# Vision tower: patch embedding, gated chunked attention and expert-mixed feed-forward network

A Trainium2 kernel in raw Bass, and a series of changes to it. Each change is traced through the code, then its result is given.

The kernel processes four images in 25 token steps of 128 as one instruction program per engine, ordered by semaphores. In the attention part every engine except sync runs `body(j, par)` for `j` from -2 to 26, and its stages work on steps `j + 2` (`LE`) down to `j - 2` (`LH`); iterations 4 to 21 run in `Fori` with two bodies per pass, and the others are unrolled. In the feed-forward part each image has seven units, six groups of four steps and one single step, numbered `u = b * UNITS + g`; the vector engine mixes expert weights into `w1T` and `w2T`, the tensor engine multiplies, the scalar and vector engines apply bias and ReLU, GpSimd forms `y`, and the sync engine stores it. `need` emits a wait for a positive integer or for any register value, and emits nothing for an integer that is zero or negative.

## The inputs

The reference program's inputs, by name, type and shape:

~~~text
x: float32 [4, 3, 224, 224]
L0_tok_W: float32 [128, 48]
L0_tok_b: float32 [128]
L0_tok_cls: float32 [1, 1, 128]
L0_attn_Wq: float32 [128, 128]
L0_attn_bq: float32 [128]
L0_attn_Wk: float32 [128, 128]
L0_attn_bk: float32 [128]
L0_attn_Wv: float32 [128, 128]
L0_attn_bv: float32 [128]
L0_attn_Wa: float32 [1, 128]
L0_attn_ba: float32 [1]
L0_attn_Wb: float32 [1, 128]
L0_attn_bb: float32 [1]
L0_attn_cwq: float32 [128, 1, 4]
L0_attn_cbq: float32 [128]
L0_attn_cwk: float32 [128, 1, 4]
L0_attn_cbk: float32 [128]
L0_attn_cwv: float32 [128, 1, 4]
L0_attn_cbv: float32 [128]
L0_attn_norm_w: float32 [128]
L0_attn_Wg: float32 [128, 128]
L0_attn_bg: float32 [128]
L0_attn_Wo: float32 [128, 128]
L0_attn_bo: float32 [128]
L0_ffn_gfc1_w: float32 [128, 128]
L0_ffn_gfc1_b: float32 [128]
L0_ffn_gfc2_w: float32 [8, 128]
L0_ffn_gfc2_b: float32 [8]
L0_ffn_W1: float32 [512, 128]
L0_ffn_b1: float32 [512]
L0_ffn_W2: float32 [128, 512]
L0_ffn_b2: float32 [128]
L0_ffn_ln_g: float32 [128]
L0_ffn_ln_b: float32 [128]
L0_ffn_tv_W1: float32 [8, 512, 128]
L0_ffn_tv_b1: float32 [8, 512]
L0_ffn_tv_W2: float32 [8, 128, 512]
L0_ffn_tv_b2: float32 [8, 128]
L0_ffn_tv_ln_g: float32 [8, 128]
L0_ffn_tv_ln_b: float32 [8, 128]
~~~

## The kernel

This version passes the check below. Parts that the changes do not touch are left out, as marked.

~~~python
import concourse.bass as bass
from concourse import mybir
from contextlib import ExitStack
F32 = mybir.dt.float32
BF16 = mybir.dt.bfloat16
ALU = mybir.AluOpType
ACT = mybir.ActivationFunctionType
AX = mybir.AxisListType
NB = 4
IMG, PATCH = 224, 4
GRID = IMG // PATCH
TOK = GRID * GRID + 1
D = 128
C = 128
STEPS = -(-TOK // C)
LAST = TOK - C * (STEPS - 1)
PIX = 3 * PATCH * PATCH
KX = PIX + 3
TAPS = 4
HIST = TAPS - 1
LEVELS = 7
EPS = 1e-5
F = 512
FB = F // D
NE = 8
LN_MERGE = 0.03
GROUP = 4
GROUPS = STEPS // GROUP
UNITS = GROUPS + 1
def need(engine, semaphore, value):
    if not isinstance(value, int) or value > 0:
        engine.wait_ge(semaphore, value)
def apart(engine):
    engine.nop(nofuse=True)
def vit_tower(nc, x, tok_WT, tok_b, tok_cls, WqT, bq, WkT, bk, WvT, bv, WaT, ba, WbT, bb, cwqT, cbq, cwkT, cbk,
# ... lines 36 to 38 left out
    with ctx:
        def sb(name, shape, dt=F32):
            return ctx.enter_context(nc.sbuf_tensor(name, shape, dt))
        def sem(name):
            return ctx.enter_context(nc.semaphore(name))
# ... lines 44 to 55 left out
        SA = sb("SA", [D, 516])
        SB = sb("SB", [D, 512])
# ... lines 58 to 66 left out
        def tile(n, *shape):
            at = offset[0]
            offset[0] += n
            t = work[:, at:at + n]
            if len(shape) == 2:
                return t.rearrange("p (a c) -> p a c", a=shape[0])
            if len(shape) == 3:
                return t.rearrange("p (a b c) -> p a b c", a=shape[0], b=shape[1])
            return t
        xt = [tile(NB * C, NB, C) for _ in range(2)]
        XW = HIST + C
# ... lines 78 to 90 left out
        Y = tile(NB * C, NB, C)
        X = [tile(NB * C, NB, C) for _ in range(2)]
# ... lines 93 to 132 left out
        bank = [ctx.enter_context(nc.psum_tensor(f"bank{i}", [D, 512], F32)) for i in range(8)]
        blk_ps, Y_ps, X_ps, small_ps = bank[0], bank[1], bank[2], bank[7]
        def by4(t):
            return t[:, :].rearrange("p (b c) -> p b c", b=NB)
# ... lines 137 to 179 left out
        kvg_ps = sem("kvg_ps")
        kvg_ready = sem("kvg_ready")
        logit_ps = sem("logit_ps")
        logit_ready = sem("logit_ready")
# ... lines 184 to 212 left out
        gs_ready = sem("gs_ready")
        gate_ready = sem("gate_ready")
        blk_ps_done = sem("blk_ps_done")
        blk_ready = sem("blk_ready")
# ... lines 217 to 233 left out
        oscale_ready = sem("oscale_ready")
        og_ready = sem("og_ready")
        ogT_ps = sem("ogT_ps")
        ogT_ready = sem("ogT_ready")
# ... lines 238 to 240 left out
        mv2_ready = sem("mv2_ready")
        var2e_ready = sem("var2e_ready")
        rstd2_ready = sem("rstd2_ready")
        hn_ready = sem("hn_ready")
        hnT_ps = sem("hnT_ps")
        hnT_ready = sem("hnT_ready")
        gf_ps = sem("gf_ps")
        relu_ready = sem("relu_ready")
        gate_summed = sem("gate_summed")
        ln2_kept = sem("ln2_kept")
        def half(t, b, k, second):
            m = 1 << k
            if b is None:
                return t.rearrange("p b (n h m) -> p b n h m", h=2, m=m)[:, :, :, second, :]
            return t[:, b, :].rearrange("p (n h m) -> p n h m", h=2, m=m)[:, :, second, :]
        def on(j, lag):
            return not isinstance(j, int) or 0 <= j + lag < STEPS
        first, last = -2, STEPS + 1
        LOOP = (4, STEPS - 3)
        assert (LOOP[1] - LOOP[0]) % 2 == 0
        def iterations(engine, body):
            for j in range(first, LOOP[0]):
                body(j, j % 2)
            with engine.Fori(LOOP[0], LOOP[1] - 1, 2) as j:
                body(j, 0)
                body(j + 1, 1)
            for j in range(LOOP[1], last + 1):
                body(j, j % 2)
        DVE_PRO = 18
        LE, LF, LI, LC, LH = 2, 1, 0, -1, -2
        block = ctx.enter_context(nc.Block())
        def row1(v):
            return v.rearrange("(a n) -> a n", a=1)
        def col1(v):
            return v.rearrange("(p a) -> p a", a=1)
        weights_early = [
            (We[0:PIX, :], tok_WT[:, :]), (We[PIX:PIX + 1, :], row1(tok_b)),
# ... lines 278 to 287 left out
        W_IN = 16 * len(weights_early)
        ffn = make_ffn(nc, ctx, sb, sem, work, locals())
        @block.sync
        def _(sp):
            sp.wait_ge(We_zero, 1)
            for dst, src in weights_early:
                sp.dma_start(dst, src).then_inc(w_in, 16)
            ffn["sync"](sp)
        @block.scalar
        def _(act):
            act.wait_ge(x_const, 2)
            for b in range(NB):
                act.dma_start(xc[0:PIX, b, 1:TOK], x[:, b, :]).then_inc(x_in, 16)
            def body(j, par):
                p = 1 - par
                if on(j, LF):
                    s = j + LF
# ... lines 305 to 308 left out
                def inverse_out(k):
                    if not on(j, LI):
                        return
                    s = j + LI
                    if k < LEVELS - 1:
                        act.wait_ge(Yps_done, 6 * s + k + 1)
                        need(act, blk_ps_done, LEVELS * s + k)
                        if k == 0:
                            nc.scalar.copy(Y, by4(Y_ps)).then_inc(Y_ready, 1)
                        else:
                            nc.scalar.copy(half(Y, None, k, 0), half(by4(Y_ps), None, k, 0)).then_inc(Y_ready, 1)
                    act.wait_ge(Xps_done, LEVELS * s + k + 1)
                    if k == 0:
                        need(act, z_ps, s - 1)
                        nc.scalar.copy(X[par], by4(X_ps)).then_inc(X_ready, 1)
                    else:
                        nc.scalar.copy(half(X[par], None, k, 1), half(by4(X_ps), None, k, 1)).then_inc(X_ready, 1)
                def kvg_out(b):
                    if on(j, LF):
                        s = j + LF
                        act.wait_ge(kvg_ps, NB * s + b + 1)
                        if b == 0:
                            need(act, gate_ready, s - 1)
                            need(act, kd_ready, s - 1)
                            need(act, vt_ready, s - 1)
                        nc.scalar.activation(kvg[p][:, b, :], bank[4 - b % 2][:, 0:384], ACT.Silu).then_inc(kvg_ready, 1)
                inverse_out(0)
                if on(j, LH):
# ... lines 337 to 389 left out
                inverse_out(6)
            iterations(act, body)
            ffn["scalar"](act)
        @block.gpsimd
        def _(pool):
# ... lines 395 to 437 left out
            nc.gpsimd.affine_select(out=xc[32:KX, :, 0:1], in_=xc[32:KX, :, 0:1], pattern=[[0, NB], [0, 1]], compare_op=ALU.is_ge,
                                    fill=0.0, base=-(PIX + 1 - 32), channel_multiplier=1)
            nc.gpsimd.affine_select(out=xc[32:KX, :, 1:TOK], in_=xc[32:KX, :, 1:TOK], pattern=[[0, NB], [0, TOK - 1]],
                                    compare_op=ALU.is_ge, fill=0.0, base=PIX + 1 - 32, channel_multiplier=-1).then_inc(x_const, 1)
            pool.wait_ge(pro_dve, DVE_PRO)
            pool.wait_ge(x_in, 16 * NB)
            def body(j, par):
                p = 1 - par
                if on(j, LF):
                    s = j + LF
                    if not isinstance(s, int) or s > 0:
                        pool.wait_ge(xs_ready, s)
                        need(pool, q_ps, s - 1)
                        need(pool, xs_shifted, s - 1)
                        apart(pool)
                        nc.gpsimd.tensor_copy(xs[p][0:KX, :, 0:HIST], xs[1 - p][0:KX, :, C:XW]).then_inc(hist_ready, 1)
                    else:
                        nc.gpsimd.memset(xs[p][0:KX, :, 0:HIST], 0.0).then_inc(hist_ready, 1)
                if on(j, LF):
                    s = j + LF
                    pool.wait_ge(logit_ready, s + 1)
                    need(pool, expo1_ready, s)
                    nc.gpsimd.tensor_tensor(expo[:, :], euler[:, :], logit[:, :], ALU.pow).then_inc(expo_ready, 1)
                    pool.wait_ge(kvg_ready, NB * (s + 1))
                    need(pool, ssk_ready, s)
                    nc.gpsimd.tensor_tensor(sq, kvg[p][:, :, 0:D], kvg[p][:, :, 0:D], ALU.mult).then_inc(sqk_ready, 1)
                if on(j, LC):
                    s = j + LC
                    pool.wait_ge(o_ready, s + 1)
                    need(pool, so2_ready, s)
                    nc.gpsimd.tensor_tensor(sq_o, o, o, ALU.mult).then_inc(sqo_ready, 1)
                if on(j, LE):
                    s = j + LE
                    need(pool, xs_ready, s - 1)
                    need(pool, h0_ps, s - 1)
                    apart(pool)
                    nc.gpsimd.tensor_copy(xt[par][0:KX, :, :], xc[:, :, bass.ds(s * C, C)]).then_inc(xt_ready, 1)
                if on(j, LF):
                    s = j + LF
# ... lines 477 to 482 left out
                if on(j, LC):
                    s = j + LC
                    pool.wait_ge(ovar_ready, s + 1)
                    need(pool, og_ready, s)
                    nc.gpsimd.tensor_tensor(oscale[:, :], ovar[:, :], half_neg[:, :], ALU.pow).then_inc(oscale_ready, 1)
                if on(j, LF):
# ... lines 489 to 495 left out
                if on(j, LE):
                    s = j + LE
                    pool.wait_ge(mv1_ready, s + 1)
                    need(pool, rstd1_ready, s)
                    apart(pool)
                    nc.gpsimd.tensor_scalar(var1e[:, :], mv1[:, :, 1], EPS, None, ALU.add).then_inc(var1e_ready, 1)
                    pool.wait_ge(var1e_ready, s + 1)
                    need(pool, rmask_done, s)
                    nc.gpsimd.tensor_tensor(rstd1[:, :], var1e[:, :], half_neg[:, :], ALU.pow).then_inc(rstd1_ready, 1)
                    pool.wait_ge(rstd1_ready, s + 1)
                    need(pool, rb_ps, s)
                    nc.gpsimd.tensor_tensor(rmat, mask_x[:, :].unsqueeze(1).broadcast_to([D, NB, KX]),
                                            rstd1[:, :].unsqueeze(2).broadcast_to([D, NB, KX]), ALU.mult).then_inc(rmask_done, 1)
                    pool.wait_ge(rmask_done, s + 1)
                    nc.gpsimd.tensor_tensor(rmat, rmat, mask_1[:, :].unsqueeze(1).broadcast_to([D, NB, KX]),
                                            ALU.add).then_inc(rmat_ready, 1)
                    pool.wait_ge(h0_kept, s + 1)
                    h = h1buf[:, :, bass.ds(s, 1), :].rearrange("p b s c -> p b (s c)")
                    apart(pool)
                    nc.gpsimd.tensor_tensor(h, h, bo_rows[:, :].unsqueeze(1).broadcast_to([D, NB, D]),
                                            ALU.add).then_inc(h0_biased, 1)
                if on(j, LI):
                    s = j + LI
                    pool.wait_ge(kvg_ready, NB * (s + 1))
                    need(pool, og_ready, s)
                    apart(pool)
                    nc.gpsimd.tensor_copy(gate_kept, kvg[par][:, :, 2 * D:3 * D]).then_inc(gate_ready, 1)
                if on(j, LH):
                    s = j + LH
                    pool.wait_ge(relu_ready, s + 1)
                    need(pool, gate_summed, s)
                    n = LAST if isinstance(s, int) and s == STEPS - 1 else C
                    nc.gpsimd.tensor_tensor(gate_sum[:, :, 0:n], gate_sum[:, :, 0:n], relu_h[:, :, 0:n],
                                            ALU.add).then_inc(gate_summed, 1)
                if on(j, LC):
                    s = j + LC
                    pool.wait_ge(mv2_ready, s + 1)
                    need(pool, rstd2_ready, s)
                    apart(pool)
                    nc.gpsimd.tensor_scalar(var2e[:, :], mv2[:, :, 1], EPS, None, ALU.add).then_inc(var2e_ready, 1)
                    pool.wait_ge(var2e_ready, s + 1)
                    need(pool, ln2_kept, s)
                    nc.gpsimd.tensor_tensor(rstd2[:, :], var2e[:, :], half_neg[:, :], ALU.pow).then_inc(rstd2_ready, 1)
            iterations(pool, body)
            ffn["gpsimd"](pool)
        @block.vector
        def _(dve):
            done = [0]
            def step_done(ins):
                done[0] += 1
                ins.then_inc(pro_dve, 1)
                dve.wait_ge(pro_dve, done[0])
            nc.vector.memset(We[:, :], 0.0).then_inc(We_zero, 1)
            nc.vector.memset(xc[32:KX, :, 0:TOK], 1.0)
            nc.vector.memset(xc[0:32, :, 0:1], 0.0)
            nc.vector.memset(xc[0:KX, :, TOK:STEPS * C], 0.0).then_inc(x_const, 1)
            dve.wait_ge(w_in, W_IN)
            step_done(nc.vector.tensor_reduce(wsum[0:KX, :], We[0:KX, :], AX.X, ALU.add))
            step_done(nc.vector.tensor_scalar(wmean[0:KX, :], wsum[0:KX, :], 1.0 / D, None, ALU.mult))
            step_done(nc.vector.memset(Wc, 0.0))
            step_done(nc.vector.tensor_scalar(Wc[0:KX, :], We[0:KX, :], wmean[0:KX, :], None, ALU.subtract))
            step_done(nc.vector.tensor_scalar(Wo_T[:, :], nat[:, 0, :], nw_col, None, ALU.mult))
            step_done(nc.vector.tensor_copy(gfc1_T[:, :], nat[:, 1, :]))
            step_done(nc.vector.memset(WcT, 0.0))
# ... lines 560 to 581 left out
            assert done[0] == DVE_PRO
            def body(j, par):
                p = 1 - par
                if on(j, LF):
                    s = j + LF
# ... lines 587 to 592 left out
                def new_blocks(k):
                    if not on(j, LI):
                        return
                    s = j + LI
                    dve.wait_ge(blk_ps_done, LEVELS * s + k + 1)
                    need(dve, Xps_done, LEVELS * (s - 1) + k + 1)
                    src = blk_ps[:, 0:NB * 64].rearrange("p (b c) -> p b c", b=NB)
                    m = 1 << k
                    nc.vector.tensor_tensor(half(newblk[k], None, k, 0), src.rearrange("p b (n m) -> p b n m", m=m),
                                            masks[:, k, :].unsqueeze(1).broadcast_to([D, NB, 64]).rearrange("p b (n m) -> p b n m", m=m),
                                            ALU.mult).then_inc(blk_ready, 1)
# ... lines 604 to 616 left out
                if on(j, LF):
                    s = j + LF
                    dve.wait_ge(expo_ready, s + 1)
                    need(dve, ab_ready, s)
                    nc.vector.tensor_scalar(expo1[:, :], expo[:, :], 1.0, None, ALU.add).then_inc(expo1_ready, 1)
                    dve.wait_ge(expo1_ready, s + 1)
                    need(dve, g_ps, s)
                    nc.vector.reciprocal(ab[:, :], expo1[:, :]).then_inc(ab_ready, 1)
                new_blocks(3)
                if on(j, LC):
                    s = j + LC
                    dve.wait_ge(pz_ps, s + 1)
                    dve.wait_ge(QMs_ready, s + 1)
                    need(dve, og_ready, s)
                    need(dve, sqo_ready, s)
                    nc.vector.tensor_tensor(o, by4(bank[6]), QMs, ALU.add).then_inc(o_ready, 1)
# ... lines 633 to 637 left out
                if on(j, LF):
# ... lines 639 to 642 left out
                    need(dve, vmean_ready, s)
                    nc.vector.tensor_reduce(vsum[:, :], kvg[p][:, :, D:2 * D], AX.X, ALU.add).then_inc(vsum_ready, 1)
                    dve.wait_ge(ssk_ready, s + 1)
                    need(dve, rk2_ready, s)
                    need(dve, knorm_ready, s)
                    nc.vector.tensor_scalar(kn2[:, :], ssk[:, :], 1e-24, None, ALU.max).then_inc(kn2_ready, 1)
                    dve.wait_ge(vsum_ready, s + 1)
                    need(dve, vt_ready, s)
                    nc.vector.tensor_scalar(vmean[:, :], vsum[:, :], 1.0 / D, None, ALU.mult).then_inc(vmean_ready, 1)
                    dve.wait_ge(kn2_ready, s + 1)
                    nc.vector.reciprocal(rk2[:, :], kn2[:, :]).then_inc(rk2_ready, 1)
# ... lines 654 to 690 left out
                if on(j, LC):
                    s = j + LC
                    dve.wait_ge(oscale_ready, s + 1)
                    dve.wait_ge(gate_ready, s + 1)
                    need(dve, ogT_ps, s)
                    for b in range(NB):
                        ins = nc.vector.scalar_tensor_tensor(og[:, b, :], o[:, b, :], oscale[:, b:b + 1], gate_kept[:, b, :],
                                                             ALU.mult, ALU.mult)
                    ins.then_inc(og_ready, 1)
                if on(j, LF):
                    s = j + LF
# ... lines 702 to 760 left out
        def _(pe):
# ... lines 762 to 776 left out
            def body(j, par):
                p = 1 - par
                F_, I_, C_, H_, E_ = on(j, LF), on(j, LI), on(j, LC), on(j, LH), on(j, LE)
                s1, s0, c, h, e = j + LF, j + LI, j + LC, j + LH, j + LE
                def level_blocks(k):
                    if not I_:
                        return
                    if k == 0:
                        pe.wait_ge(B_ready, s0 + 1)
                    else:
                        pe.wait_ge(Y_ready, 6 * s0 + k)
                    need(pe, blk_ready, LEVELS * s0 + k)
                    for b in range(NB):
                        rhs = half(ident4, 0, k, 0) if k == 0 else half(Y, b, k, 0)
                        ins = mm(blk_ps[:, b * 64:(b + 1) * 64], Bm[par][:, b, :], rhs, start=True, stop=True)
                    ins.then_inc(blk_ps_done, 1)
# ... lines 793 to 812 left out
                def kvg_rows(b):
                    t = bank[4 - b % 2]
                    mm(t[:, 0:384], xs[p][:, b, HIST:XW], SA[:, 0:384], start=True, stop=False)
                    mm(t[:, 0:256], xs[p][:, b, 1:1 + C], SB[:, 0:256], start=False, stop=True).then_inc(kvg_ps, 1)
# ... lines 817 to 851 left out
                if F_:
                    pe.wait_ge(kvg_ready, NB * s1 + 1)
                    kvg_rows(2)
                    pe.wait_ge(kvg_ready, NB * s1 + 2)
                    kvg_rows(3)
                    need(pe, gs_ready, s1)
# ... lines 858 to 883 left out
                if F_:
                    pe.wait_ge(kvg_ready, NB * s1 + 3)
                    mm(bank[4][:, :], SA[:, 384:512], xs[p][:, :, HIST:XW], start=True, stop=False)
                    mm(bank[4][:, :], SB[:, 384:512], xs[p][:, :, 1:1 + C], start=False, stop=True).then_inc(q_ps, 1)
                level_blocks(4)
                if F_:
                    pe.wait_ge(kvg_ready, NB * s1 + 4)
                    for b in range(NB):
                        ins = tr(by4(bank[3])[:, b, :], kvg[p][:, b, 0:D], ident[:, :])
# ... lines 893 to 926 left out
                if C_:
                    pe.wait_ge(og_ready, c + 1)
                    for b in range(NB):
                        ins = tr(by4(bank[6])[:, b, :], og[:, b, :], ident[:, :])
# ... lines 931 to 939 left out
                if C_:
# ... lines 941 to 944 left out
                    ins.then_inc(wo_ps, 1)
            iterations(pe, body)
            ffn["tensor"](pe)
def make_ffn(nc, ctx, sb, sem, work, A):
# ... lines 949 to 953 left out
    def tile(*shape):
        n = 1
        for k in shape:
            n *= k
        t = work[:, at[0]:at[0] + n]
        at[0] += n
        if len(shape) == 2:
            t = t.rearrange("p (a c) -> p a c", a=shape[0])
        if len(shape) == 3:
            t = t.rearrange("p (a b c) -> p a b c", a=shape[0], b=shape[1])
        return t
    tv1 = tile(NE, FB, D)
    tv2 = tile(NE, FB, D)
    w1nat = tile(FB, D)
    w2nat = tile(FB, D)
    w1T = [tile(FB, D) for _ in range(2)]
    w2T = [tile(FB, D) for _ in range(2)]
    tvb2 = tile(NE, D)
    b2mix = tile(NB, D)
    tvlg = tile(NE, D)
    tvlb = tile(NE, D)
    lng = tile(D)
    lnb = tile(D)
    lns = tile(2, D)
    ghT = tile(GROUP, C)
    hid = [tile(GROUP * C) for _ in range(FB)]
    fhn = tile(GROUP, D)
    fhnb = tile(GROUP, D)
    res = tile(GROUP, D)
    nrm = tile(GROUP, D)
    y = [tile(GROUP, D) for _ in range(2)]
    assert at[0] <= 27648 - NB * D, at[0]
    tvb1 = sb("tvb1", [D, NE, FB])
    b1nat = sb("b1nat", [D, FB])
    b1mix = sb("b1mix", [D, NB, FB])
    gh = sb("gh", [D, NB])
    ghm = sb("ghm", [D, NB])
    gfc2T = sb("gfc2T", [D, NE])
    gfc2b = sb("gfc2b", [D, NE])
    g_all = sb("g_all", [D, NB, NE])
    fst = sb("fst", [D, GROUP, 6])
    fmv = sb("fmv", [D, GROUP, 2])
    fve = sb("fve", [D, GROUP])
    frs = sb("frs", [D, GROUP])
    half_neg = A["half_neg"]
    fw_in = sem("fw_in")
# ... lines 1000 to 1003 left out
    chain = sem("chain")
    mix_step = sem("mix_step")
    bias_ready = sem("bias_ready")
    fhn_ready = sem("fhn_ready")
# ... lines 1008 to 1021 left out
    y2 = sem("y2")
    y_ready = sem("y_ready")
    y_out = [sem("y_out0"), sem("y_out1")]
    def row(v):
        return v.partition_broadcast(D)
    loads = [
        (gfc2T[:, :], A["gfc2_wT"][:, :]), (gfc2b[:, :], row(A["gfc2_b"])),
        (w1nat.rearrange("p a c -> p (a c)"), W1[:, :]), (w2nat, W2.rearrange("(a p) d -> p a d", p=D)),
        (b1nat[:, :], b1[:, :]), (tvb1[:, :, :], tv_b1[:, :, :]),
        (tvb2.rearrange("p a c -> p (a c)"), row(tv_b2.rearrange("e d -> (e d)"))),
        (tvlg.rearrange("p a c -> p (a c)"), row(A["tv_ln_g"].rearrange("e d -> (e d)"))),
        (tvlb.rearrange("p a c -> p (a c)"), row(A["tv_ln_b"].rearrange("e d -> (e d)"))),
        (lns[:, 0, :], row(A["ln_g"])), (lns[:, 1, :], row(A["ln_b"])),
    ]
    loads += [(b2mix[:, b, :], row(b2)) for b in range(NB)]
    loads += [(tv1[:, e].rearrange("p a c -> p (a c)"), tv_W1[e]) for e in range(NE)]
    loads += [(tv2[:, e], tv_W2[e].rearrange("(a p) d -> p a d", p=D)) for e in range(NE)]
    LOADED = 16 * len(loads)
    def units(engine, body, image_start=None):
        for b in range(NB):
            if image_start is not None:
                image_start(b)
            start = 0
            if b == 0:
                body(0, 0, 0, 0, GROUP)
                body(0, 1, 1, 1, GROUP)
                start = 2
            with engine.Fori(start, GROUPS - 1, 2) as g:
                body(b, g, b * UNITS + g, b % 2, GROUP)
                body(b, g + 1, b * UNITS + g + 1, 1 - b % 2, GROUP)
            body(b, GROUPS, b * UNITS + GROUPS, (b * UNITS + GROUPS) % 2, 1)
    def sync(sp):
        sp.wait_ge(A["gate_summed"], STEPS)
        sp.wait_ge(A["hn_ready"], STEPS)
        for dst, src in loads:
            sp.dma_start(dst, src).then_inc(fw_in, 16)
        def body(b, g, u, par, n):
            sp.wait_ge(y_ready, u + 1)
            if n == GROUP:
                dst = out[b, bass.ds(g * (GROUP * C), GROUP * C), :].rearrange("(t p) d -> p t d", p=C)
                sp.dma_start(dst, y[par][:, :, :]).then_inc(y_out[par], 16)
            else:
                sp.dma_start(out[b, (STEPS - 1) * C:TOK, :], y[par][0:LAST, 0, :]).then_inc(y_out[par], 16)
        units(sp, body)
        sp.wait_ge(y_out[0], 16 * (NB * UNITS // 2))
        sp.wait_ge(y_out[1], 16 * (NB * UNITS // 2))
    def vector(dve):
        count = [0]
        def link(ins):
            count[0] += 1
            ins.then_inc(chain, 1)
            dve.wait_ge(chain, count[0])
        def mix(b):
            for e in range(NE):
                if e:
                    dve.wait_ge(mix_step, 2 * NE * b + 2 * e)
                elif b >= 2:
                    dve.wait_ge(out_ps, UNITS * (b - 1))
                nc.vector.scalar_tensor_tensor(w1T[b % 2], tv1[:, e], g_all[:, b, e:e + 1], w1T[b % 2] if e else w1nat, ALU.mult, ALU.add).then_inc(mix_step, 1)
                nc.vector.scalar_tensor_tensor(w2T[b % 2], tv2[:, e], g_all[:, b, e:e + 1], w2T[b % 2] if e else w2nat, ALU.mult, ALU.add).then_inc(mix_step, 1)
        dve.wait_ge(A["gate_summed"], STEPS)
        nc.vector.tensor_reduce(gh[:, :], gate_sum, AX.X, ALU.add).then_inc(gh_sum, 1)
        dve.wait_ge(gh_sum, 1)
        nc.vector.tensor_scalar(ghm[:, :], gh[:, :], 1.0 / TOK, None, ALU.mult).then_inc(gh_ready, 1)
        dve.wait_ge(g_ps2, 1)
        dve.wait_ge(fw_in, LOADED)
        nc.vector.tensor_tensor(g_all[:, :, :], bank[0][:, 0:NB * NE].rearrange("p (b e) -> p b e", b=NB),
                                gfc2b[:, :].unsqueeze(1).broadcast_to([D, NB, NE]), ALU.add).then_inc(g_ready, 1)
        dve.wait_ge(g_ready, 1)
        mix(0)
        for e in range(NE):
            for b in range(NB):
                nc.vector.scalar_tensor_tensor(b1mix[:, b, :], tvb1[:, e, :], g_all[:, b, e:e + 1], b1mix[:, b, :] if e else b1nat[:, :], ALU.mult, ALU.add)
                ins = nc.vector.scalar_tensor_tensor(b2mix[:, b, :], tvb2[:, e, :], g_all[:, b, e:e + 1], b2mix[:, b, :], ALU.mult, ALU.add)
            link(ins)
        for dst, src, base in ((lng, tvlg, lns[:, 0, :]), (lnb, tvlb, lns[:, 1, :])):
            link(nc.vector.tensor_reduce(dst, src.rearrange("p e d -> p d e"), AX.X, ALU.add))
            link(nc.vector.scalar_tensor_tensor(dst, base, -float(NE), dst, ALU.mult, ALU.add))
            link(nc.vector.scalar_tensor_tensor(dst, dst, LN_MERGE, base, ALU.mult, ALU.add))
        nc.vector.memset(fst[:, :, :], 0.0).then_inc(bias_ready, 1)
        def normed(b, g, u, n):
            need(dve, fhT_ps, u)
            need(dve, fhnb_ready, u)
            for t in range(n):
                s = g * GROUP + t
                st = ln2[:, bass.ds(s, 1), b, :].rearrange("p s m -> p (s m)")
                ins = nc.vector.tensor_scalar(fhn[:, t, :], h1buf[:, b, bass.ds(s, 1), :].rearrange("p s c -> p (s c)"),
                                              st[:, 0:1], st[:, 1:2], ALU.subtract, ALU.mult)
            ins.then_inc(fhn_ready, 1)
        def body(b, g, u, par, n):
            normed(b, g, u, n)
            for i, f in enumerate((1, 3)):
                dve.wait_ge(hid_ps, FB * u + f + 1)
                nc.vector.tensor_scalar(hid[f][:, 0:n * C], bank[f % 2][:, 0:n * C], b1mix[:, b, f:f + 1], 0.0, ALU.add, ALU.max).then_inc(hid_dve, 1)
            dve.wait_ge(out_ps, u + 1)
            dve.wait_ge(fhnb_ready, u + 1)
            nc.vector.tensor_tensor(res[:, 0:n, :], by4(bank[2])[:, 0:n, :], fhnb[:, 0:n, :], ALU.add).then_inc(res_ready, 1)
            dve.wait_ge(res_ready, u + 1)
            apart(dve)
            for t in range(n):
                ins = nc.vector.bn_stats(fst[:, t, :], res[:, t, :])
            ins.then_inc(fst_done, 1)
            dve.wait_ge(fst_done, u + 1)
            apart(dve)
            for t in range(n):
                ins = nc.vector.bn_aggr(fmv[:, t, :], fst[:, t, :])
            ins.then_inc(fmv_ready, 1)
            dve.wait_ge(frs_ready, u + 1)
            need(dve, y1, u)
            for t in range(n):
                ins = nc.vector.tensor_scalar(nrm[:, t, :], res[:, t, :], fmv[:, t, 0:1], frs[:, t:t + 1], ALU.subtract, ALU.mult)
            ins.then_inc(nrm_ready, 1)
        units(dve, body, lambda b: mix(b + 1) if b + 1 < NB else None)
    def scalar(act):
        def body(b, g, u, par, n):
            act.wait_ge(fhT_ps, u + 1)
            need(act, hid_ps, FB * u)
            nc.scalar.copy(ghT[:, 0:n, :], by4(bank[3])[:, 0:n, :]).then_inc(fhT_ready, 1)
            for i, f in enumerate((0, 2)):
                act.wait_ge(hid_ps, FB * u + f + 1)
                nc.scalar.activation(hid[f][:, 0:n * C], bank[f % 2][:, 0:n * C], ACT.Relu, bias=b1mix[:, b, f:f + 1]).then_inc(hid_act, 1)
        act.wait_ge(bias_ready, 1)
        units(act, body)
    def gpsimd(pool):
        pool.wait_ge(bias_ready, 1)
        def body(b, g, u, par, n):
            pool.wait_ge(fhn_ready, u + 1)
            need(pool, res_ready, u)
            nc.gpsimd.tensor_tensor(fhnb[:, 0:n, :], fhn[:, 0:n, :], b2mix[:, b, :].unsqueeze(1).broadcast_to([D, n, D]), ALU.add).then_inc(fhnb_ready, 1)
            pool.wait_ge(fmv_ready, u + 1)
            apart(pool)
            nc.gpsimd.tensor_scalar(fve[:, 0:n], fmv[:, 0:n, 1], EPS, None, ALU.add).then_inc(fve_ready, 1)
            pool.wait_ge(fve_ready, u + 1)
            need(pool, nrm_ready, u)
            nc.gpsimd.tensor_tensor(frs[:, 0:n], fve[:, 0:n], half_neg[:, 0:n], ALU.pow).then_inc(frs_ready, 1)
            pool.wait_ge(nrm_ready, u + 1)
            need(pool, y_out[par], (u - par) * 8)
            nc.gpsimd.tensor_tensor(y[par][:, 0:n, :], nrm[:, 0:n, :], lng.unsqueeze(1).broadcast_to([D, n, D]), ALU.mult).then_inc(y1, 1)
            pool.wait_ge(y1, u + 1)
            nc.gpsimd.tensor_tensor(y[par][:, 0:n, :], y[par][:, 0:n, :], lnb.unsqueeze(1).broadcast_to([D, n, D]), ALU.add).then_inc(y2, 1)
            pool.wait_ge(y2, u + 1)
            apart(pool)
            nc.gpsimd.tensor_tensor(y[par][:, 0:n, :], y[par][:, 0:n, :], h1buf[:, b, bass.ds(g * GROUP, n), :], ALU.add).then_inc(y_ready, 1)
        units(pool, body)
    def tensor(pe):
        mm, tr = nc.tensor.matmul, nc.tensor.transpose
        pe.wait_ge(gh_ready, 1)
        pe.wait_ge(fw_in, LOADED)
        for b in range(NB):
            ins = mm(bank[0][:, b * NE:(b + 1) * NE], ghm[:, b:b + 1].broadcast_to([D, D]), gfc2T[:, :], start=True, stop=True)
        ins.then_inc(g_ps2, 1)
        def to_cols(u, n):
            pe.wait_ge(fhn_ready, u + 1)
            need(pe, fhT_ready, u)
            for t in range(n):
                ins = tr(by4(bank[3])[:, t, :], fhn[:, t, :], ident[:, :])
            ins.then_inc(fhT_ps, 1)
        def body(b, g, u, par, n):
            to_cols(u, n)
            pe.wait_ge(fhT_ready, u + 1)
            w1, w2 = w1T[b % 2], w2T[b % 2]
            def hidden(f):
                if f == 0:
                    need(pe, hid_act, 2 * u)
                elif f == 1:
                    need(pe, hid_dve, 2 * u)
                elif f == 2:
                    pe.wait_ge(hid_act, 2 * u + 1)
                else:
                    pe.wait_ge(hid_dve, 2 * u + 1)
                mm(bank[f % 2][:, 0:n * C], w1[:, f, :], ghT[:, 0:n, :].rearrange("p t c -> p (t c)"), start=True, stop=True).then_inc(hid_ps, 1)
            def project(f):
                pe.wait_ge((hid_act, hid_dve)[f % 2], 2 * u + f // 2 + 1)
                if f == 0:
                    need(pe, res_ready, u)
                for t in range(n):
                    ins = mm(by4(bank[2])[:, t, :], hid[f][:, t * C:(t + 1) * C], w2[:, f, :], start=(f == 0 and t == 0),
                             stop=(f == FB - 1), skip_group_check=True)
                if f == FB - 1:
                    ins.then_inc(out_ps, 1)
            hidden(0)
            hidden(1)
            hidden(2)
            project(0)
            hidden(3)
            project(1)
            project(2)
            project(3)
        units(pe, body, lambda b: pe.wait_ge(mix_step, 2 * NE * (b + 1)))
    return {"sync": sync, "vector": vector, "scalar": scalar, "gpsimd": gpsimd, "tensor": tensor}
_INS = ['x'] + ['L0_tok_' + n for n in ('W', 'b', 'cls')] + ['L0_attn_' + n for n in (
    'Wq', 'bq', 'Wk', 'bk', 'Wv', 'bv', 'Wa', 'ba', 'Wb', 'bb', 'cwq', 'cbq', 'cwk', 'cbk', 'cwv', 'cbv', 'norm_w',
    'Wg', 'bg', 'Wo', 'bo')] + ['L0_ffn_' + n for n in (
        'gfc1_w', 'gfc1_b', 'gfc2_w', 'gfc2_b', 'W1', 'b1', 'W2', 'b2', 'ln_g', 'ln_b', 'tv_W1', 'tv_b1', 'tv_W2',
        'tv_b2', 'tv_ln_g', 'tv_ln_b')]
_TRANSPOSED = ['L0_tok_W'] + ['L0_attn_' + n for n in ('Wq', 'Wk', 'Wv', 'Wa', 'Wb', 'Wg', 'Wo')] + [
    'L0_ffn_gfc1_w', 'L0_ffn_gfc2_w', 'L0_ffn_W1', 'L0_ffn_W2']
def kernel(**inputs):
    import numpy as _np
    import concourse.bacc as _bacc
    from concourse import mybir as _mybir
    from concourse.bass_utils import run_bass_kernel_spmd as _run
    nc = _bacc.Bacc("TRN2", target_bir_lowering=False, num_devices=1)
    arrays, args = {}, []
    for name in _INS:
        a = _np.asarray(inputs[name])
        if name == 'x':
# ... lines 1229 to 1237 left out
        elif name == 'L0_ffn_tv_b1':
            a = a.reshape(NE, FB, D).transpose(2, 0, 1)
        a = _np.ascontiguousarray(a)
        arrays[f"in_{name}_dram"] = a
        args.append(nc.dram_tensor(f"in_{name}_dram", a.shape, _mybir.dt.from_np(a.dtype), kind="ExternalInput").ap())
    args.append(nc.dram_tensor("out_0_dram", (NB, TOK, D), _mybir.dt.float32, kind="ExternalOutput").ap())
# ... lines 1244 to 1247 left out
~~~

## The check

Each version is built for the chip and then run in the instruction-level simulator with its race detector on. The run must end, and the outputs must be finite and agree with the reference within bounds. A version can fail by a data race (a PSUM bank conflict among them), a semaphore race, a deadlock, NaN or inf, wrong values, a read of memory that it has not written, or a refusal by the build. The simulator fills memory that was never written with NaN and refuses most reads of bytes that still belong to an earlier tile.

## Change 1, to the kernel above

~~~diff
--- before.py
+++ after.py
@@ -256,7 +256,7 @@
         def on(j, lag):
             return not isinstance(j, int) or 0 <= j + lag < STEPS
         first, last = -2, STEPS + 1
-        LOOP = (4, STEPS - 3)
+        LOOP = (2, STEPS - 3)
         assert (LOOP[1] - LOOP[0]) % 2 == 0
         def iterations(engine, body):
             for j in range(first, LOOP[0]):
@@ -453,6 +453,12 @@
                         nc.gpsimd.tensor_copy(xs[p][0:KX, :, 0:HIST], xs[1 - p][0:KX, :, C:XW]).then_inc(hist_ready, 1)
                     else:
                         nc.gpsimd.memset(xs[p][0:KX, :, 0:HIST], 0.0).then_inc(hist_ready, 1)
+                if on(j, LI):
+                    s = j + LI
+                    pool.wait_ge(kvg_ready, NB * (s + 1))
+                    need(pool, og_ready, s)
+                    apart(pool)
+                    nc.gpsimd.tensor_copy(gate_kept, kvg[par][:, :, 2 * D:3 * D]).then_inc(gate_ready, 1)
                 if on(j, LF):
                     s = j + LF
                     pool.wait_ge(logit_ready, s + 1)
@@ -514,12 +520,6 @@
                     apart(pool)
                     nc.gpsimd.tensor_tensor(h, h, bo_rows[:, :].unsqueeze(1).broadcast_to([D, NB, D]),
                                             ALU.add).then_inc(h0_biased, 1)
-                if on(j, LI):
-                    s = j + LI
-                    pool.wait_ge(kvg_ready, NB * (s + 1))
-                    need(pool, og_ready, s)
-                    apart(pool)
-                    nc.gpsimd.tensor_copy(gate_kept, kvg[par][:, :, 2 * D:3 * D]).then_inc(gate_ready, 1)
                 if on(j, LH):
                     s = j + LH
                     pool.wait_ge(relu_ready, s + 1)
@@ -1131,7 +1131,13 @@
             for t in range(n):
                 ins = nc.vector.tensor_scalar(nrm[:, t, :], res[:, t, :], fmv[:, t, 0:1], frs[:, t:t + 1], ALU.subtract, ALU.mult)
             ins.then_inc(nrm_ready, 1)
-        units(dve, body, lambda b: mix(b + 1) if b + 1 < NB else None)
+        for b in range(NB):
+            if b + 1 < NB:
+                mix(b + 1)
+            with dve.Fori(0, GROUPS - 1, 2) as g:
+                body(b, g, b * UNITS + g, b % 2, GROUP)
+                body(b, g + 1, b * UNITS + g + 1, 1 - b % 2, GROUP)
+            body(b, GROUPS, b * UNITS + GROUPS, 0, 1)
     def scalar(act):
         def body(b, g, u, par, n):
             act.wait_ge(fhT_ps, u + 1)
@@ -1141,7 +1147,11 @@
                 act.wait_ge(hid_ps, FB * u + f + 1)
                 nc.scalar.activation(hid[f][:, 0:n * C], bank[f % 2][:, 0:n * C], ACT.Relu, bias=b1mix[:, b, f:f + 1]).then_inc(hid_act, 1)
         act.wait_ge(bias_ready, 1)
-        units(act, body)
+        for b in range(NB):
+            with act.Fori(0, GROUPS - 1, 2) as g:
+                body(b, g, b * UNITS + g, b % 2, GROUP)
+                body(b, g + 1, b * UNITS + g + 1, 1 - b % 2, GROUP)
+            body(b, GROUPS, b * UNITS + GROUPS, 0, 1)
     def gpsimd(pool):
         pool.wait_ge(bias_ready, 1)
         def body(b, g, u, par, n):
@@ -1155,7 +1165,7 @@
             need(pool, nrm_ready, u)
             nc.gpsimd.tensor_tensor(frs[:, 0:n], fve[:, 0:n], half_neg[:, 0:n], ALU.pow).then_inc(frs_ready, 1)
             pool.wait_ge(nrm_ready, u + 1)
-            need(pool, y_out[par], (u - par) * 8)
+            need(pool, y_out[par], (u - par) * 8 if isinstance(u, int) else (u - par) * 8)
             nc.gpsimd.tensor_tensor(y[par][:, 0:n, :], nrm[:, 0:n, :], lng.unsqueeze(1).broadcast_to([D, n, D]), ALU.mult).then_inc(y1, 1)
             pool.wait_ge(y1, u + 1)
             nc.gpsimd.tensor_tensor(y[par][:, 0:n, :], y[par][:, 0:n, :], lnb.unsqueeze(1).broadcast_to([D, n, D]), ALU.add).then_inc(y2, 1)
~~~

The `gate_kept` copy moves ahead of the `expo` work in the GpSimd body, `LOOP` starts at 2, and the vector and scalar FFN loops run unpeeled from unit 0. Two things are to be checked: whether the copy's `og_ready` wait can be met without any later instruction of the same GpSimd body, and whether every `need` threshold stays valid in the first pass of each longer loop.

The moved block has `s = j + LI`, which is `j`. At `j = 0` `need(pool, og_ready, s)` gets the integer 0 and emits nothing. At `j = 1` it waits for `og_ready` to be 1. That count comes from `ins.then_inc(og_ready, 1)` for step 0, which the vector engine also runs at `j = 1`, because `LC` is -1.

Before that instruction the vector body has `dve.wait_ge(expo_ready, s + 1)` with `s = 2`, so it needs 3. GpSimd issued `expo` for steps 0 and 1 at `j = -1` and `j = 0`, which makes 2. The `expo` of step 2 now stands behind the copy, and so does the `oscale_ready` increment that `og` needs. GpSimd waits for `og`, the vector engine waits for `expo`, and neither instruction stream can advance.

In the longer loops `need(pool, gate_summed, s)` at `j = 2`, and the waits on `fhT_ps`, `fhnb_ready`, `y1` and `hid_ps` at `u = 0`, ask for 0 and hold. The loops are never entered, since `j = 1` is unrolled before them and deadlocks.

Verdict: it deadlocks.

Result: the version deadlocked.

~~~text
DeadlockException: Deadlock detected!
simulate(): machine quiescent with 40 timeline(s) still parked — deadlock:
  Core 0: DVE waits for PL, PL waits for DVE.
  The program has branches, so an instruction said to be still to come may never run.
  Core 0: DVE is stuck at I-2182 (EventSemaphore, just before kernel.py:621): expo_ready (Sem126) is 2 and must be >= 3. PL I-1226 (TensorTensor, kernel.py:466) would add 1, but comes 3 
~~~

## Change 2, to the kernel above

~~~diff
--- before.py
+++ after.py
@@ -1207,7 +1207,12 @@
             project(1)
             project(2)
             project(3)
-        units(pe, body, lambda b: pe.wait_ge(mix_step, 2 * NE * (b + 1)))
+        for b in range(NB):
+            pe.wait_ge(mix_step, 2 * NE * (b + 1))
+            with pe.Fori(0, GROUPS - 1, 2) as g:
+                body(b, g, b * UNITS + g, b % 2, GROUP)
+                body(b, g + 1, b * UNITS + g + 1, 1 - b % 2, GROUP)
+            body(b, GROUPS, b * UNITS + GROUPS, 0, 1)
     return {"sync": sync, "vector": vector, "scalar": scalar, "gpsimd": gpsimd, "tensor": tensor}
 _INS = ['x'] + ['L0_tok_' + n for n in ('W', 'b', 'cls')] + ['L0_attn_' + n for n in (
     'Wq', 'bq', 'Wk', 'bk', 'Wv', 'bv', 'Wa', 'ba', 'Wb', 'bb', 'cwq', 'cbq', 'cwk', 'cbk', 'cwv', 'cbv', 'norm_w',
~~~

The tensor engine's FFN part replaces the `units` call by its own loops, which run every image's groups, the first image's included, from 0 inside `Fori`. Two things are to be checked: whether the `need` waits on `fhT_ready`, `hid_act`, `hid_dve` and `res_ready` pass at once when `u` is zero at run time, and whether each image's `mix_step` wait still precedes its first use of `w1T` and `w2T`.

With `b = 0` and `g = 0` in a register, `u` is a register value, so `need` emits real waits. Their thresholds are `u` for `fhT_ready`, `2 * u` for `hid_act`, `2 * u` for `hid_dve` and `u` for `res_ready`, all 0. A semaphore at 0 satisfies each. At `u = 1` they are 1, 2, 2 and 1, the same numbers that the peeled integer call used. `Fori(0, GROUPS - 1, 2)` visits 0, 2 and 4, so the order is units 0 to 5 and then 6, seven per image, and `out_ps` still reaches 28.

`mix(b)` makes 2 increments for each of 8 experts, 16 per image. `pe.wait_ge(mix_step, 2 * NE * (b + 1))` asks for 16, 32, 48 and 64, and it stands directly before each image's `Fori`. The first reads of `w1T[b % 2]` and `w2T[b % 2]` are in `hidden(0)` and `project(0)`, both after that wait. The literal 0 for `par` in the last unit selects nothing, because this `body` never reads `par`.

Verdict: it passes the check.

Result: the version passed the check.

## Change 3, on top of change 2

~~~diff
--- before.py
+++ after.py
@@ -1131,7 +1131,13 @@
             for t in range(n):
                 ins = nc.vector.tensor_scalar(nrm[:, t, :], res[:, t, :], fmv[:, t, 0:1], frs[:, t:t + 1], ALU.subtract, ALU.mult)
             ins.then_inc(nrm_ready, 1)
-        units(dve, body, lambda b: mix(b + 1) if b + 1 < NB else None)
+        for b in range(NB):
+            if b + 1 < NB:
+                mix(b + 1)
+            with dve.Fori(0, GROUPS - 1, 2) as g:
+                body(b, g, b * UNITS + g, b % 2, GROUP)
+                body(b, g + 1, b * UNITS + g + 1, 1 - b % 2, GROUP)
+            body(b, GROUPS, b * UNITS + GROUPS, 0, 1)
     def scalar(act):
         def body(b, g, u, par, n):
             act.wait_ge(fhT_ps, u + 1)
@@ -1207,12 +1213,7 @@
             project(1)
             project(2)
             project(3)
-        for b in range(NB):
-            pe.wait_ge(mix_step, 2 * NE * (b + 1))
-            with pe.Fori(0, GROUPS - 1, 2) as g:
-                body(b, g, b * UNITS + g, b % 2, GROUP)
-                body(b, g + 1, b * UNITS + g + 1, 1 - b % 2, GROUP)
-            body(b, GROUPS, b * UNITS + GROUPS, 0, 1)
+        units(pe, body, lambda b: pe.wait_ge(mix_step, 2 * NE * (b + 1)))
     return {"sync": sync, "vector": vector, "scalar": scalar, "gpsimd": gpsimd, "tensor": tensor}
 _INS = ['x'] + ['L0_tok_' + n for n in ('W', 'b', 'cls')] + ['L0_attn_' + n for n in (
     'Wq', 'bq', 'Wk', 'bk', 'Wv', 'bv', 'Wa', 'ba', 'Wb', 'bb', 'cwq', 'cbq', 'cwk', 'cbk', 'cwv', 'cbv', 'norm_w',
~~~

The vector engine's FFN part gets its own loops from group 0 without peeled units, and the tensor engine's part goes back to calling `units`. Two things are to be checked: whether `mix(b + 1)` still runs before image `b`'s units with its `out_ps` guard on the reused `w1T` and `w2T`, and whether both engines still visit the same units in the same order with matching semaphore counts.

The loop calls `mix(b + 1)` for `b` of 0, 1 and 2 before that image's `Fori`, the place where `image_start(b)` called it. `mix(2)` rewrites `w1T[0]` and `w2T[0]` after `dve.wait_ge(out_ps, UNITS * (b - 1))`, which is 7; `mix(3)` waits for 14. `out_ps` gains one per unit on the last `project(3)` matmul, so 7 means that image 0's units 0 to 6 are complete. The Trainium skill's page "TensorE: Matmul & The Clock Gate" says that matmuls complete in program order, so every earlier read of those weights is over too.

The tensor engine visits units 0 and 1 peeled, 2 to 5 in `Fori`, then 6. The vector engine visits 0 to 5 in `Fori`, then 6. Both use `u = b * UNITS + g`. For each unit the vector engine adds 1 to `fhn_ready` and 2 to `hid_dve`, and waits for `hid_ps` of `4u + 2` and `4u + 4`, out of the 4 that the tensor engine adds. At `u = 0` its `need` waits on `fhT_ps`, `fhnb_ready` and `y1` ask for 0 and pass.

Verdict: it passes the check.

Result: the version passed the check.

## Change 4, on top of change 3

~~~diff
--- before.py
+++ after.py
@@ -1147,7 +1147,11 @@
                 act.wait_ge(hid_ps, FB * u + f + 1)
                 nc.scalar.activation(hid[f][:, 0:n * C], bank[f % 2][:, 0:n * C], ACT.Relu, bias=b1mix[:, b, f:f + 1]).then_inc(hid_act, 1)
         act.wait_ge(bias_ready, 1)
-        units(act, body)
+        for b in range(NB):
+            with act.Fori(0, GROUPS - 1, 2) as g:
+                body(b, g, b * UNITS + g, b % 2, GROUP)
+                body(b, g + 1, b * UNITS + g + 1, 1 - b % 2, GROUP)
+            body(b, GROUPS, b * UNITS + GROUPS, 0, 1)
     def gpsimd(pool):
         pool.wait_ge(bias_ready, 1)
         def body(b, g, u, par, n):
@@ -1161,7 +1165,7 @@
             need(pool, nrm_ready, u)
             nc.gpsimd.tensor_tensor(frs[:, 0:n], fve[:, 0:n], half_neg[:, 0:n], ALU.pow).then_inc(frs_ready, 1)
             pool.wait_ge(nrm_ready, u + 1)
-            need(pool, y_out[par], (u - par) * 8)
+            need(pool, y_out[par], (u - par) * 8 if isinstance(u, int) else (u - par) * 8)
             nc.gpsimd.tensor_tensor(y[par][:, 0:n, :], nrm[:, 0:n, :], lng.unsqueeze(1).broadcast_to([D, n, D]), ALU.mult).then_inc(y1, 1)
             pool.wait_ge(y1, u + 1)
             nc.gpsimd.tensor_tensor(y[par][:, 0:n, :], y[par][:, 0:n, :], lnb.unsqueeze(1).broadcast_to([D, n, D]), ALU.add).then_inc(y2, 1)
@@ -1213,7 +1217,12 @@
             project(1)
             project(2)
             project(3)
-        units(pe, body, lambda b: pe.wait_ge(mix_step, 2 * NE * (b + 1)))
+        for b in range(NB):
+            pe.wait_ge(mix_step, 2 * NE * (b + 1))
+            with pe.Fori(0, GROUPS - 1, 2) as g:
+                body(b, g, b * UNITS + g, b % 2, GROUP)
+                body(b, g + 1, b * UNITS + g + 1, 1 - b % 2, GROUP)
+            body(b, GROUPS, b * UNITS + GROUPS, 0, 1)
     return {"sync": sync, "vector": vector, "scalar": scalar, "gpsimd": gpsimd, "tensor": tensor}
 _INS = ['x'] + ['L0_tok_' + n for n in ('W', 'b', 'cls')] + ['L0_attn_' + n for n in (
     'Wq', 'bq', 'Wk', 'bk', 'Wv', 'bv', 'Wa', 'ba', 'Wb', 'bb', 'cwq', 'cbq', 'cwk', 'cbk', 'cwv', 'cbv', 'norm_w',
~~~

The scalar and tensor engines' FFN parts get their own unpeeled loops from group 0, and the GpSimd wait on `y_out` gains a conditional with two equal arms. Two things are to be checked: whether the waits on `hid_ps`, `hid_act`, `hid_dve` and `fhT_ready` hold the right values when `u` starts at run-time zero, and whether the literal `par` of 0 in each image's last unit affects any buffer or semaphore.

At run-time `u = 0` the scalar body waits for `fhT_ps` of 1, for `hid_ps` of 0, then for `hid_ps` of 1 and 3. The tensor body asks `fhT_ready`, `hid_act` and `hid_dve` for 0 before overwriting `bank[3]`, `bank[0]` and `bank[1]`, and these pass. It transposes and adds `fhT_ps`; the scalar engine copies `ghT` and adds `fhT_ready`. `hidden(0)` and `hidden(1)` make `hid_ps` 2, after which `hidden(2)` waits for `hid_act` of 1 and `hidden(3)` for `hid_dve` of 1. The scalar engine's `activation` and the vector engine's `tensor_scalar`, which drain the first two results, supply one each. Each unit adds 4 to `hid_ps` and 2 to each of `hid_act` and `hid_dve`, so `FB * u` and `2 * u` count earlier units exactly.

The last unit of images 1 and 3 is `u = 13` and `u = 27`, whose parity is 1 while the literal is 0. The scalar and tensor bodies never read `par`. `y[par]` and `y_out[par]` are used by GpSimd and sync, which still call `units` with `(b * UNITS + GROUPS) % 2`. The two arms of the `y_out` conditional are the same formula.

Verdict: it passes the check.

Result: the version passed the check.

## Change 5, on top of change 3

~~~diff
--- before.py
+++ after.py
@@ -256,7 +256,7 @@
         def on(j, lag):
             return not isinstance(j, int) or 0 <= j + lag < STEPS
         first, last = -2, STEPS + 1
-        LOOP = (4, STEPS - 3)
+        LOOP = (2, STEPS - 3)
         assert (LOOP[1] - LOOP[0]) % 2 == 0
         def iterations(engine, body):
             for j in range(first, LOOP[0]):
@@ -453,6 +453,12 @@
                         nc.gpsimd.tensor_copy(xs[p][0:KX, :, 0:HIST], xs[1 - p][0:KX, :, C:XW]).then_inc(hist_ready, 1)
                     else:
                         nc.gpsimd.memset(xs[p][0:KX, :, 0:HIST], 0.0).then_inc(hist_ready, 1)
+                if on(j, LI):
+                    s = j + LI
+                    pool.wait_ge(kvg_ready, NB * (s + 1))
+                    need(pool, og_ready, s)
+                    apart(pool)
+                    nc.gpsimd.tensor_copy(gate_kept, kvg[par][:, :, 2 * D:3 * D]).then_inc(gate_ready, 1)
                 if on(j, LF):
                     s = j + LF
                     pool.wait_ge(logit_ready, s + 1)
@@ -514,12 +520,6 @@
                     apart(pool)
                     nc.gpsimd.tensor_tensor(h, h, bo_rows[:, :].unsqueeze(1).broadcast_to([D, NB, D]),
                                             ALU.add).then_inc(h0_biased, 1)
-                if on(j, LI):
-                    s = j + LI
-                    pool.wait_ge(kvg_ready, NB * (s + 1))
-                    need(pool, og_ready, s)
-                    apart(pool)
-                    nc.gpsimd.tensor_copy(gate_kept, kvg[par][:, :, 2 * D:3 * D]).then_inc(gate_ready, 1)
                 if on(j, LH):
                     s = j + LH
                     pool.wait_ge(relu_ready, s + 1)
@@ -1037,16 +1037,9 @@
     loads += [(tv1[:, e].rearrange("p a c -> p (a c)"), tv_W1[e]) for e in range(NE)]
     loads += [(tv2[:, e], tv_W2[e].rearrange("(a p) d -> p a d", p=D)) for e in range(NE)]
     LOADED = 16 * len(loads)
-    def units(engine, body, image_start=None):
+    def units(engine, body):
         for b in range(NB):
-            if image_start is not None:
-                image_start(b)
-            start = 0
-            if b == 0:
-                body(0, 0, 0, 0, GROUP)
-                body(0, 1, 1, 1, GROUP)
-                start = 2
-            with engine.Fori(start, GROUPS - 1, 2) as g:
+            with engine.Fori(0, GROUPS - 1, 2) as g:
                 body(b, g, b * UNITS + g, b % 2, GROUP)
                 body(b, g + 1, b * UNITS + g + 1, 1 - b % 2, GROUP)
             body(b, GROUPS, b * UNITS + GROUPS, (b * UNITS + GROUPS) % 2, 1)
@@ -1147,7 +1140,11 @@
                 act.wait_ge(hid_ps, FB * u + f + 1)
                 nc.scalar.activation(hid[f][:, 0:n * C], bank[f % 2][:, 0:n * C], ACT.Relu, bias=b1mix[:, b, f:f + 1]).then_inc(hid_act, 1)
         act.wait_ge(bias_ready, 1)
-        units(act, body)
+        for b in range(NB):
+            with act.Fori(0, GROUPS - 1, 2) as g:
+                body(b, g, b * UNITS + g, b % 2, GROUP)
+                body(b, g + 1, b * UNITS + g + 1, 1 - b % 2, GROUP)
+            body(b, GROUPS, b * UNITS + GROUPS, 0, 1)
     def gpsimd(pool):
         pool.wait_ge(bias_ready, 1)
         def body(b, g, u, par, n):
@@ -1161,7 +1158,7 @@
             need(pool, nrm_ready, u)
             nc.gpsimd.tensor_tensor(frs[:, 0:n], fve[:, 0:n], half_neg[:, 0:n], ALU.pow).then_inc(frs_ready, 1)
             pool.wait_ge(nrm_ready, u + 1)
-            need(pool, y_out[par], (u - par) * 8)
+            need(pool, y_out[par], (u - par) * 8 if isinstance(u, int) else (u - par) * 8)
             nc.gpsimd.tensor_tensor(y[par][:, 0:n, :], nrm[:, 0:n, :], lng.unsqueeze(1).broadcast_to([D, n, D]), ALU.mult).then_inc(y1, 1)
             pool.wait_ge(y1, u + 1)
             nc.gpsimd.tensor_tensor(y[par][:, 0:n, :], y[par][:, 0:n, :], lnb.unsqueeze(1).broadcast_to([D, n, D]), ALU.add).then_inc(y2, 1)
@@ -1213,7 +1210,12 @@
             project(1)
             project(2)
             project(3)
-        units(pe, body, lambda b: pe.wait_ge(mix_step, 2 * NE * (b + 1)))
+        for b in range(NB):
+            pe.wait_ge(mix_step, 2 * NE * (b + 1))
+            with pe.Fori(0, GROUPS - 1, 2) as g:
+                body(b, g, b * UNITS + g, b % 2, GROUP)
+                body(b, g + 1, b * UNITS + g + 1, 1 - b % 2, GROUP)
+            body(b, GROUPS, b * UNITS + GROUPS, 0, 1)
     return {"sync": sync, "vector": vector, "scalar": scalar, "gpsimd": gpsimd, "tensor": tensor}
 _INS = ['x'] + ['L0_tok_' + n for n in ('W', 'b', 'cls')] + ['L0_attn_' + n for n in (
     'Wq', 'bq', 'Wk', 'bk', 'Wv', 'bv', 'Wa', 'ba', 'Wb', 'bb', 'cwq', 'cbq', 'cwk', 'cbk', 'cwv', 'cbv', 'norm_w',
~~~

`LOOP` starts at 2, the `gate_kept` copy moves ahead of the `expo` work in the GpSimd body, and the remaining FFN loops lose their peeled units. Two things are to be checked: whether all waits are right when the first loop passes use register values for `j` and `u`, and whether the `og_ready` count the moved copy awaits can be reached before GpSimd issues that iteration's `oscale_ready` increment.

With `LOOP` at 2, `body(j, 0)` and `body(j + 1, 1)` give iterations 2 and 3 their former parities. `need(pool, gate_summed, s)` asks for 0 at `j = 2` and passes. At run-time `u = 0` the waits on `hid_ps`, `fhT_ready`, `hid_act`, `hid_dve`, `res_ready` and `y_out[0]` ask for 0 as well. These waits hold, but all of them come after the unrolled iteration `j = 1`.

There the moved copy has `s = 1`, so `need(pool, og_ready, s)` asks for 1. Step 0's `og` is formed by the vector engine in its own iteration 1, behind `dve.wait_ge(oscale_ready, s + 1)` with `s = 0`. GpSimd issues that first `oscale_ready` increment in iteration 1 too, further down than the copy.

The vector engine is held even earlier: its `dve.wait_ge(expo_ready, s + 1)` with `s = 2` needs 3, while GpSimd has added 2, for steps 0 and 1. Step 2's `expo` also follows the copy. GpSimd stands at `og_ready` 0 of 1, the vector engine at `expo_ready` 2 of 3, and each holds back what the other needs.

Verdict: it deadlocks.

Result: the version deadlocked.

~~~text
DeadlockException: Deadlock detected!
simulate(): machine quiescent with 40 timeline(s) still parked — deadlock:
  Core 0: DVE waits for PL, PL waits for DVE.
  The program has branches, so an instruction said to be still to come may never run.
  Core 0: DVE is stuck at I-2148 (EventSemaphore, just before kernel.py:621): expo_ready (Sem126) is 2 and must be >= 3. PL I-1222 (TensorTensor, kernel.py:466) would add 1, but comes 3 
~~~
